# A change to a kernel

A Trainium2 kernel in raw Bass for eight cores. Each change is traced through the code before it is run; then its result is given, and at the end why.

## The inputs

From the reference program:

~~~python
kernel_name = 'mk_prb_d1_jaxref_r8_5e906a'
~~~

The reference program's inputs, by name, type and shape, before any split over the cores:

~~~text
L0_attn_x: float32 [2, 1024, 512]
L0_attn_Wq: float32 [512, 16, 32]
L0_attn_bq: float32 [16, 32]
L0_attn_Wk: float32 [512, 16, 8]
L0_attn_bk: float32 [16, 8]
L0_attn_Wv: float32 [512, 16, 8]
L0_attn_bv: float32 [16, 8]
L0_ffn_w1: float32 [1792, 512]
L0_ffn_w1_scale: float32 [14, 4]
L0_ffn_w3: float32 [1792, 512]
L0_ffn_w3_scale: float32 [14, 4]
L0_ffn_w2: float32 [512, 1792]
L0_ffn_w2_scale: float32 [4, 14]
~~~

## The kernel

This version passes the check below. Lines that stand in the diff are not repeated here, as marked.

~~~python
from contextlib import ExitStack
import concourse.bass as bass
from concourse import mybir
F32 = mybir.dt.float32
BF16 = mybir.dt.bfloat16
F32R = mybir.dt.float32r
ALU = mybir.AluOpType
ACT = mybir.ActivationFunctionType
AX = mybir.AxisListType
# ... lines 10 to 48 stand in the diff
        def sb(name, shape, dt=F32):
            return ctx.enter_context(nc.sbuf_tensor(name, shape, dt))
        def ps(name, shape):
            return ctx.enter_context(nc.psum_tensor(name, shape, F32))
        def sem(name):
            return ctx.enter_context(nc.semaphore(name))
        acc = sb("acc", [P, TILES, E])
        xn = sb("xn", [P, TILES, E])
        xT_hi = sb("xT_hi", [P, KB, T], F32R)
        xT_lo = sb("xT_lo", [P, KB, T], F32R)
        w_raw = sb("w_raw", [P, NBLK, MATS, E])
        gu_hi = sb("gu_hi", [P, GU_RING, 2, E], F32R)
        gu_lo = sb("gu_lo", [P, GU_RING, 2, E], F32R)
        dn_hi = sb("dn_hi", [P, DN_RING, E], F32R)
        dn_lo = sb("dn_lo", [P, DN_RING, E], F32R)
# ... lines 64 to 88 stand in the diff
        guess = sb("guess", [P, TILES])
        rstd = sb("rstd", [P, TILES])
        newton = sb("newton", [P, TILES])
        eps = sb("eps", [P, 1])
        warm = sb("warm", [P, 2])
        products = wq_raw[:].rearrange("p kb n -> p (kb n)")
        ps_g = ps("ps_g", [P, 2, BANK])
        ps_u = ps("ps_u", [P, 2, BANK])
        ps_y = ps("ps_y", [P, TILES, BANK])
# ... lines 98 to 119 stand in the diff
        def by_kb(w):
# ... lines 121 to 126 stand in the diff
                sp.dma_start(w_raw[:, n, GATE:UP + 1], w_all[n, :, GATE:UP + 1]).then_inc(gu_in[n], 16)
# ... lines 128 to 154 stand in the diff
            load_down(NBLK - 1)
            for i, (t, cols) in enumerate(OUT_PIECES):
                sp.wait_ge(acc_done, i + 1)
                sp.dma_start(out_tiles[t][:, cols], acc[:, t, cols]).then_inc(stored, 16)
# ... lines 159 to 181 stand in the diff
                parts = [(kb, a, w) for a, w in ((xT_hi, wq_hi), (xT_lo, wq_hi), (xT_hi, wq_lo)) for kb in range(KB)]
                pe.wait_ge(wq_hi_done, 1)
# ... lines 184 to 191 stand in the diff
                    if n >= 2:
                        pe.wait_ge(freed, n - 1)
                    pe.wait_ge(gu_hi_done, gu_count(n, m))
                    parts = [(kb, w, xt) for w, xt in ((gu_hi, xT_hi), (gu_hi, xT_lo), (gu_lo, xT_hi))
                             for kb in range(KB)]
                    for i, (kb, w, xt) in enumerate(parts):
                        if i == 2 * KB:
                            pe.wait_ge(gu_lo_done, gu_count(n, m))
# ... lines 200 to 250 stand in the diff
            def gate_up_hi(n):
                act.wait_ge(gu_scaled, gu_count(n, UP))
                if n >= GU_RING:
                    act.wait_ge(u_done, n - GU_RING + 1)
                nc.scalar.copy(gu_hi[:, n % GU_RING], w_raw[:, n, GATE:UP + 1]).then_inc(gu_hi_done, 1)
            def down_scale(n):
                act.wait_ge(dn_in[n], 16)
                for j in range(KB):
                    w = w_raw[:, n, DOWN, j * P:(j + 1) * P]
                    s = DOWN * KB + j
                    last = nc.scalar.mul(w, w, scale[:, n, s:s + 1])
                last.then_inc(dn_scaled_act, 1)
            def down_hi(n):
                if n in DN_SCALED_BY_ACT:
                    act.wait_ge(dn_scaled_act, upto(DN_SCALED_BY_ACT, n))
                else:
                    act.wait_ge(dn_scaled_dve, n + 1)
                if n >= DN_RING:
                    act.wait_ge(y_done, n - DN_RING + 1)
                nc.scalar.copy(dn_hi[:, n % DN_RING], w_raw[:, n, DOWN]).then_inc(dn_hi_done, 1)
            def move_queries():
                act.wait_ge(q_done, TILES)
                nc.scalar.copy(query[:], ps_y[:, :, 0:DH]).then_inc(q_moved, 1)
            def silu(n):
                act.wait_ge(g_done, n + 1)
                if n >= H_RING:
                    act.wait_ge(prod_done, n - H_RING + 1)
                nc.scalar.activation(gate[:, n % H_RING], ps_g[:, n % 2, 0:T], ACT.Silu).then_inc(silu_done, 1)
            def hidden_hi(n):
                act.wait_ge(prod_done, n + 1)
                if n >= H_RING:
                    act.wait_ge(y_done, n - H_RING + 1)
                nc.scalar.copy(h_hi[:, n % H_RING], ps_u[:, n % 2, 0:T]).then_inc(hhi_done, 1)
            act.wait_ge(eps_set, 1)
# ... lines 285 to 307 stand in the diff
                    act.wait_ge(exp_ready, 1)
                    nc.scalar.activation(scores[:], scores[:], ACT.Exp, scale=float(D) ** -0.5).then_inc(exp_done, 1)
# ... lines 310 to 316 stand in the diff
                for later in DN_SCALE_AT.get(n, []):
                    down_scale(later)
        @block.gpsimd
        def _(pool):
            def gate_up_lo(n):
                pool.wait_ge(gu_hi_done, gu_count(n, UP))
                nc.gpsimd.tensor_tensor(gu_lo[:, n % GU_RING], w_raw[:, n, GATE:UP + 1],
                                        gu_hi[:, n % GU_RING].bitcast(F32), ALU.subtract).then_inc(gu_lo_done, 1)
            def down_lo(n):
                pool.wait_ge(dn_hi_done, n + 1)
                nc.gpsimd.tensor_tensor(dn_lo[:, n % DN_RING], w_raw[:, n, DOWN], dn_hi[:, n % DN_RING].bitcast(F32),
# ... lines 328 to 336 stand in the diff
                    pool.wait_ge(gu_hi_done, gu_count(n, m))
                    nc.gpsimd.tensor_tensor(gu_lo[:, n, m], w_raw[:, n, m], gu_hi[:, n, m].bitcast(F32), ALU.subtract
                                            ).then_inc(gu_lo_done, 1)
            for n in range(NBLK):
                for later in SPLIT_AT.get(n, [])[:1]:
                    gate_up_lo(later)
                for later in DN_SPLIT_AT.get(n, []):
                    down_lo(later)
                for later in SPLIT_AT.get(n, [])[1:]:
                    gate_up_lo(later)
        @block.vector
        def _(dve):
            def layernorm_step(what, t):
# ... lines 350 to 361 stand in the diff
                    step = nc.vector.tensor_scalar(half_var[:, one], mean_var[:, t, 1:2], EPS, -0.5, ALU.add, ALU.mult)
                elif what == "guess":
                    dve.wait_ge(sqrt_done, t + 1)
# ... lines 365 to 376 stand in the diff
                nc.vector.tensor_scalar(xn[:, t], acc[:, t], mean_var[:, t, 0:1], rstd[:, t:t + 1],
                                        ALU.subtract, ALU.mult).then_inc(xn_done, 1)
# ... lines 379 to 385 stand in the diff
                    dve.wait_ge(gu_in[n], 16)
                if n == 0 and m == GATE:
                    dve.wait_ge(scale_copied, 1)
                w = by_kb(w_raw[:, n, m])
                nc.vector.tensor_tensor(w, w, scale_operand(scale_ps[:, n], m * KB, KB), ALU.mult
                                        ).then_inc(gu_scaled, 1)
            def scale_gate_up(n):
                dve.wait_ge(gu_in[n], 16)
                w = w_raw[:, n, GATE:UP + 1].rearrange("p m (kb n) -> p (m kb) n", kb=KB)
                nc.vector.tensor_tensor(w, w, scale_operand(scale_ps[:, n], 0, 2 * KB), ALU.mult).then_inc(gu_scaled, 1)
            def scale_down(n):
                dve.wait_ge(dn_in[n], 16)
                w = by_kb(w_raw[:, n, DOWN])
                nc.vector.tensor_tensor(w, w, scale_operand(scale_ps[:, n], DOWN * KB, KB), ALU.mult
                                        ).then_inc(dn_scaled_dve, 1)
            def hidden_product(n):
                dve.wait_ge(silu_done, n + 1)
                dve.wait_ge(u_done, n + 1)
                up = ps_u[:, n % 2, 0:T]
                nc.vector.tensor_tensor(up, gate[:, n % H_RING], up, ALU.mult).then_inc(prod_done, 1)
            def hidden_lo(n):
                dve.wait_ge(hhi_done, n + 1)
                if n >= H_RING:
                    dve.wait_ge(y_done, n - H_RING + 1)
                nc.vector.tensor_tensor(h_lo[:, n % H_RING], ps_u[:, n % 2, 0:T], h_hi[:, n % H_RING].bitcast(F32),
                                        ALU.subtract).then_inc(hlo_done, 1)
            def sum_query_weights():
                dve.wait_ge(wq_in, 16)
                nc.vector.tensor_reduce(wq_sum[:], wq_raw[:].rearrange("p kb (n r) -> p kb n r", r=REP), AX.X,
                                        ALU.add).then_inc(wq_summed, 1)
# ... lines 416 to 425 stand in the diff
                ins.then_inc(att_ops, 1)
            def att_wait():
# ... lines 428 to 445 stand in the diff
                                               k.unsqueeze(1).broadcast_to([P, D, D, HKV]), ALU.mult))
            def score_sums(t):
                att_wait()
                att_op(nc.vector.tensor_reduce(scores[:, t], deh, AX.X, ALU.add))
            def subtract_top():
                att_wait()
                att_op(nc.vector.tensor_reduce(top[:], scores[:], AX.X, ALU.max))
                att_wait()
                nc.vector.tensor_tensor(scores[:], scores[:], top[:].unsqueeze(3).broadcast_to([P, TILES, D, D]),
                                        ALU.subtract).then_inc(exp_ready, 1)
            def softmax_total():
                dve.wait_ge(exp_done, 1)
                att_op(nc.vector.tensor_reduce(total[:], scores[:], AX.X, ALU.add))
                att_wait()
                att_op(nc.vector.reciprocal(total[:], total[:]))
            def value_products(t):
                att_wait()
                v = ps_kv[:, t, DH:2 * DH].rearrange("p (e h) -> p h e", e=D)
                att_op(nc.vector.tensor_tensor(dhe, scores[:, t].unsqueeze(2).broadcast_to([P, D, HKV, D]),
                                               v.unsqueeze(1).broadcast_to([P, D, HKV, D]), ALU.mult))
            def value_sums(t):
                att_wait()
                att_op(nc.vector.tensor_reduce(att_out[:, t].rearrange("p (d h) -> p d h", d=D), dhe, AX.X, ALU.add))
            def add_attention():
                att_wait()
                o = att_out[:].rearrange("p t (d h) -> p t d h", d=D)
                att_op(nc.vector.tensor_tensor(o, o, total[:].unsqueeze(3).broadcast_to([P, TILES, D, HKV]), ALU.mult))
                att_wait()
                a = acc[:].rearrange("p t (n r) -> p t n r", r=REP)
# ... lines 475 to 483 stand in the diff
                6: [subtract_top],
                7: [softmax_total],
                8: [lambda: value_products(0)],
# ... lines 487 to 520 stand in the diff
           L0_ffn_w1, L0_ffn_w1_scale, L0_ffn_w3, L0_ffn_w3_scale, L0_ffn_w2, L0_ffn_w2_scale):
    import numpy as np
    import concourse.bacc as bacc
    from concourse.bass_utils import run_bass_kernel_spmd
# ... lines 525 to 530 stand in the diff
    inter, dim = w1.shape
# ... lines 532 to 541 stand in the diff
    nc = bacc.Bacc("TRN2", target_bir_lowering=False, num_devices=1)
    args = [nc.dram_tensor(name, a.shape, mybir.dt.from_np(a.dtype), kind="ExternalInput").ap()
            for name, a in in_maps[0].items()]
    out = nc.dram_tensor("out", x_parts[0].shape, F32, kind="ExternalOutput").ap()
    fused_block(nc, *args, out)
    result = run_bass_kernel_spmd(nc, in_maps, core_ids=list(range(CORES)))
    return np.stack([r["out"] for r in result.results]).reshape(x.shape)
~~~

## The check

Each version is built for the chip and then run in the instruction-level simulator with its race detector on. The run must end, and the outputs must be finite and agree with the reference within bounds. A version can fail by a data race, a semaphore race, a deadlock, NaN or inf, wrong values, a read of memory that it has not written, or a refusal by the build. The simulator fills memory that was never written with NaN and refuses most reads of bytes that still belong to an earlier tile.

## Change 1, to the kernel above

~~~diff
--- before.py
+++ after.py
@@ -10,39 +10,39 @@
 CORES = 8
 P = 128
 EPS = 1e-5
-WARM_UP = 10
+WARM_UP = 6
 GATE, UP, DOWN = 0, 1, 2
-def fused_block(nc: bass.Bass, x, wq, bq, wk, bk, wv, bv, w_all, scales, identity, out):
+def fused_block(nc: bass.Bass, x, rows, wq, wkv_all, w_all, out):
     T, E = x.shape
-    D, HKV = wk.shape[1], wk.shape[2]
-    H = wq.shape[2]
-    REP = H // HKV
+    NBLK, _, MATS, _ = w_all.shape
     KB = E // P
-    NBLK, _, MATS, _ = w_all.shape
     TILES = T // P
-    DH = D * HKV
+    DH = wkv_all.shape[3]
+    REP = wq.shape[2] // DH
+    HKV = 8
+    D = DH // HKV
     SCALES = MATS * KB
     BANK = 512
-    GU_RING, DN_RING, H_RING, DOWN_LAG = 4, 4, 3, 2
+    GU_RING, DN_RING, H_RING = 4, 4, 3
     LAST = NBLK - 1
+    BY_MATRIX = 3
     assert TILES == 2 and T <= BANK and DH == P and DH * REP == E == BANK and TILES * 2 * DH <= BANK
-    assert NBLK * SCALES <= BANK and NBLK > 8
+    assert NBLK * SCALES <= BANK and NBLK > 8 and rows.shape == (REP, 3 * DH + NBLK * SCALES)
+    SCALE_AT = {1: [3, 4], 2: [5, 6]} | {n: [n + 4] for n in range(3, NBLK - 4)}
+    SPLIT_AT = {1: [3], 2: [4, 5]} | {n: [n + 3] for n in range(3, NBLK - 3)}
+    DN_SCALE_AT = {2: [2], 3: [3, 4], 4: [5, 6]} | {n: [n + 2] for n in range(5, NBLK - 2)}
+    DN_SPLIT_AT = {1: [0], 2: [1], 3: [2], 4: [3, 4], 5: [5, 6]} | {n: [n + 1] for n in range(6, NBLK - 1)}
     DN_SCALED_BY_ACT = range(2, NBLK)
-    SCALE_AT = {0: [3], 1: [4, 5]} | {n: [n + 4] for n in range(2, NBLK - 4)}
-    SPLIT_AT = {1: [3, 4]} | {n: [n + 3] for n in range(2, NBLK - 3)}
-    DN_SCALE_AT = {1: [2], 2: [3], 3: [4], 4: [5, 6]} | {n: [n + 2] for n in range(5, NBLK - 2)}
-    DN_SPLIT_AT = {n: [n] for n in range(5)} | {5: [5, 6]} | {n: [n + 1] for n in range(6, NBLK - 1)}
+    DOWN_AT = {3: [0, 1]} | {n: [n - 2] for n in range(4, NBLK)}
     EXP_STEP = 7
-    LN_STEPS = [("stats 0", 0), ("stats 1", 0), ("moments", 0), ("stats 0", 1), ("half_var", 0), ("guess", 0),
-                ("newton", 0), ("stats 1", 1), ("rstd", 0), ("moments", 1), ("half_var", 1), ("guess", 1),
-                ("newton", 1), ("rstd", 1)]
-    HALVES = (slice(0, E // 2), slice(E // 2, E))
-    OUT_PIECES = [(0, slice(0, E)), (1, slice(0, 3 * E // 4)), (1, slice(3 * E // 4, E))]
+    LN_STEPS = [("stats", 0), ("moments", 0), ("half_var", 0), ("stats", 1), ("guess", 0), ("newton", 0), ("rstd", 0),
+                ("moments", 1), ("half_var", 1), ("guess", 1), ("newton", 1), ("rstd", 1)]
+    OUT_PIECES = [(0, slice(0, E)), (1, slice(0, E // 2)), (1, slice(E // 2, E))]
+    ROW_BQ, ROW_BKV, ROW_SCALES = slice(0, DH), slice(DH, 3 * DH), slice(3 * DH, 3 * DH + NBLK * SCALES)
     x_tiles = x.rearrange("(t p) e -> t p e", p=P)
     out_tiles = out.rearrange("(t p) e -> t p e", p=P)
     def upto(blocks, n):
         return sum(b <= n for b in blocks)
-    BY_MATRIX = 3
     def gu_count(n, m):
         return 2 * n + m + 1 if n < BY_MATRIX else BY_MATRIX + n + 1
     with ExitStack() as ctx:
@@ -64,25 +64,24 @@
         gate = sb("gate", [P, H_RING, T])
         h_hi = sb("h_hi", [P, H_RING, T], F32R)
         h_lo = sb("h_lo", [P, H_RING, T], F32R)
-        wq_raw = sb("wq_raw", [P, KB, D * H])
+        wq_raw = sb("wq_raw", [P, KB, DH * REP])
         wq_sum = sb("wq_sum", [P, KB, DH])
-        wkv = sb("wkv", [P, 2, KB, DH])
+        wkv = sb("wkv", [P, KB, 2, DH])
         wq_hi = sb("wq_hi", [P, KB, DH], F32R)
         wq_lo = sb("wq_lo", [P, KB, DH], F32R)
         wkv_hi = sb("wkv_hi", [P, KB, 2, DH], F32R)
         wkv_lo = sb("wkv_lo", [P, KB, 2, DH], F32R)
-        bq_raw = sb("bq_raw", [P, D * H])
-        bq_sum = sb("bq_sum", [P, DH])
-        bkv = sb("bkv", [P, 2 * DH])
+        row = sb("row", [REP, 3 * DH + NBLK * SCALES])
         scale = sb("scale", [P, NBLK, SCALES])
         warm_up = sb("warm_up", [P, BANK], BF16)
         ident = sb("ident", [P, P])
+        ones = sb("ones", [P, P])
         query = sb("query", [P, TILES, DH])
         scores = sb("scores", [P, TILES, D, D])
         top = sb("top", [P, TILES, D])
         total = sb("total", [P, TILES, D])
         att_out = sb("att_out", [P, TILES, DH])
-        stats = sb("stats", [P, TILES, 2, 6])
+        stats = sb("stats", [P, TILES, 6])
         mean_var = sb("mean_var", [P, TILES, 2])
         half_var = sb("half_var", [P, TILES])
         std = sb("std", [P, TILES])
@@ -98,22 +97,22 @@
         ps_kv = ps("ps_kv", [P, TILES, 2 * DH])
         ps_scale = ps("ps_scale", [P, BANK])
         scale_ps = ps_scale[:, 0:NBLK * SCALES].rearrange("p (n s) -> p n s", n=NBLK)
-        x_in = [[sem(f"x_in{t}_{half}") for half in range(2)] for t in range(TILES)]
+        x_in = [sem(f"x_in{t}") for t in range(TILES)]
         gu_in = [sem(f"gu_in{n}") for n in range(NBLK)]
         dn_in = [sem(f"dn_in{n}") for n in range(NBLK)]
-        wkv_in = [sem(s) for s in ("wk_in", "wv_in")]
-        scale_in, ident_in, wq_in, bias_in, stored = (
-            sem(s) for s in ("scale_in", "ident_in", "wq_in", "bias_in", "stored"))
-        warm_up_set, eps_set, ln_ops, sqrt_done, xn_done, t_done, xhi_done, xlo_done = (
-            sem(s) for s in ("warm_up_set", "eps_set", "ln_ops", "sqrt_done", "xn_done", "t_done", "xhi_done", "xlo_done"))
-        scale_copied = sem("scale_copied")
+        rows_in, wkv_in, wq_in, stored = (sem(s) for s in ("rows_in", "wkv_in", "wq_in", "stored"))
+        warm_up_set, eps_set, ones_set, ident_set, ln_ops, sqrt_done, xn_done, t_done, xhi_done, xlo_done = (
+            sem(s) for s in ("warm_up_set", "eps_set", "ones_set", "ident_set", "ln_ops", "sqrt_done", "xn_done", "t_done",
+                             "xhi_done", "xlo_done"))
+        scale_spread, scale_copied = (sem(s) for s in ("scale_spread", "scale_copied"))
         gu_scaled, gu_hi_done, gu_lo_done = (sem(s) for s in ("gu_scaled", "gu_hi_done", "gu_lo_done"))
         dn_scaled_dve, dn_scaled_act, dn_hi_done, dn_lo_done = (
             sem(s) for s in ("dn_scaled_dve", "dn_scaled_act", "dn_hi_done", "dn_lo_done"))
-        wkv_hi_done, wkv_lo_done, wq_summed, wq_hi_done, wq_lo_done, bq_summed = (
-            sem(s) for s in ("wkv_hi_done", "wkv_lo_done", "wq_summed", "wq_hi_done", "wq_lo_done", "bq_summed"))
-        g_done, u_done, silu_done, prod_done, hhi_done, hlo_done, y_done, acc_done = (
-            sem(s) for s in ("g_done", "u_done", "silu_done", "prod_done", "hhi_done", "hlo_done", "y_done", "acc_done"))
+        wkv_hi_done, wkv_lo_done, wq_summed, wq_hi_done, wq_lo_done = (
+            sem(s) for s in ("wkv_hi_done", "wkv_lo_done", "wq_summed", "wq_hi_done", "wq_lo_done"))
+        g_done, u_done, silu_done, prod_done, hhi_done, hlo_done, y_done, piece_done, acc_done = (
+            sem(s) for s in ("g_done", "u_done", "silu_done", "prod_done", "hhi_done", "hlo_done", "y_done", "piece_done",
+                             "acc_done"))
         kv_done, q_done, q_moved, att_ops, exp_ready, exp_done = (
             sem(s) for s in ("kv_done", "q_done", "q_moved", "att_ops", "exp_ready", "exp_done"))
         block = ctx.enter_context(nc.Block())
@@ -121,6 +120,7 @@
             return w.rearrange("p (kb n) -> p kb n", kb=KB)
         def scale_operand(scales_of_block, first, count):
             return scales_of_block[:, first:first + count].unsqueeze(2).broadcast_to([P, count, P])
+        KB_HALVES = (slice(0, KB // 2), slice(KB // 2, KB))
         @block.sync
         def _(sp):
             def load_gate_up(n):
@@ -128,27 +128,14 @@
             def load_down(n):
                 sp.dma_start(w_raw[:, n, DOWN], w_all[n, :, DOWN]).then_inc(dn_in[n], 16)
             for t in range(TILES):
-                for half, cols in enumerate(HALVES):
-                    sp.dma_start(acc[:, t, cols], x_tiles[t][:, cols]).then_inc(x_in[t][half], 16)
-            for m, w in enumerate((wk, wv)):
-                sp.dma_start(wkv[:, m], w.rearrange("(kb p) d h -> p kb (d h)", p=P)).then_inc(wkv_in[m], 16)
-            sp.dma_start(ident[:], identity).then_inc(ident_in, 16)
-            sp.dma_start(scale[:], scales.rearrange("(o n) s -> o n s", o=1).broadcast_to([P, NBLK, SCALES])
-                         ).then_inc(scale_in, 16)
-            load_gate_up(0)
-            load_gate_up(1)
-            sp.dma_start(wq_raw[:], wq.rearrange("(kb p) d h -> p kb (d h)", p=P)).then_inc(wq_in, 16)
-            load_gate_up(2)
+                sp.dma_start(acc[:, t], x_tiles[t]).then_inc(x_in[t], 16)
+            sp.dma_start(row[:], rows).then_inc(rows_in, 16)
+            sp.dma_start(wkv[:], wkv_all).then_inc(wkv_in, 16)
+            for n in range(3):
+                load_gate_up(n)
+            sp.dma_start(wq_raw[:], wq).then_inc(wq_in, 16)
             load_down(0)
-            sp.dma_start(bq_raw[:], bq.rearrange("(o d) h -> o (d h)", o=1).broadcast_to([P, D * H])
-                         ).then_inc(bias_in, 16)
-            sp.dma_start(bkv[:, 0:DH], bk.rearrange("(o d) h -> o (d h)", o=1).broadcast_to([P, DH])
-                         ).then_inc(bias_in, 16)
-            sp.dma_start(bkv[:, DH:], bv.rearrange("(o d) h -> o (d h)", o=1).broadcast_to([P, DH])
-                         ).then_inc(bias_in, 16)
-            load_gate_up(3)
-            load_down(1)
-            for n in range(4, NBLK):
+            for n in range(3, NBLK):
                 load_gate_up(n)
                 load_down(n - 2)
             load_down(NBLK - 2)
@@ -159,23 +146,45 @@
             sp.wait_ge(stored, 16 * len(OUT_PIECES))
         @block.tensor
         def _(pe):
+            def warm(count):
+                for _i in range(count):
+                    pe.matmul(ps_g[:, 0, :], warm_up[:, 0:P], warm_up[:], start=True, stop=True)
             def transpose_tile(t):
                 pe.wait_ge(xn_done, t + 1)
                 for kb in range(KB):
-                    last = pe.transpose(ps_y[:, t, kb * P:(kb + 1) * P], xn[:, t, kb * P:(kb + 1) * P], ident[:])
+                    last = pe.transpose(ps_u[:, t, kb * P:(kb + 1) * P], xn[:, t, kb * P:(kb + 1) * P], ident[:])
                 last.then_inc(t_done, 1)
-            def keys_values(t):
+            def key_value_bias():
+                pe.wait_ge(rows_in, 16)
+                pe.wait_ge(ones_set, 1)
+                pe.matmul(ps_kv[:], ones[0:REP, :], row[:, ROW_BKV].unsqueeze(1).broadcast_to([REP, TILES, 2 * DH]),
+                          start=True, stop=False)
+            def spread_scales():
+                pe.matmul(ps_scale[:, 0:NBLK * SCALES], ones[0:REP, :], row[:, ROW_SCALES], start=True, stop=True
+                          ).then_inc(scale_spread, 1)
+            def query_bias():
+                for t in range(TILES):
+                    pe.matmul(ps_y[:, t, 0:DH], ones[0:REP, :], row[:, ROW_BQ], start=True, stop=False)
+            def keys_values_hi(t):
                 cols = slice(t * P, (t + 1) * P)
-                parts = [(kb, a, w) for a, w in ((xT_hi, wkv_hi), (xT_lo, wkv_hi), (xT_hi, wkv_lo)) for kb in range(KB)]
                 pe.wait_ge(xhi_done, t + 1)
-                pe.wait_ge(wkv_hi_done, 2)
-                for i, (kb, a, w) in enumerate(parts):
-                    if i == KB:
-                        pe.wait_ge(xlo_done, t + 1)
-                    if i == 2 * KB:
-                        pe.wait_ge(wkv_lo_done, 2)
-                    last = pe.matmul(ps_kv[:, t, :], a[:, kb, cols], w[:, kb].rearrange("p m n -> p (m n)"),
-                                     start=(i == 0), stop=(i == len(parts) - 1))
+                for kb in range(KB):
+                    if t == 0 and kb % 2 == 0:
+                        pe.wait_ge(wkv_hi_done, kb // 2 + 1)
+                    pe.matmul(ps_kv[:, t, :], xT_hi[:, kb, cols], wkv_hi[:, kb].rearrange("p m n -> p (m n)"),
+                              start=False, stop=False)
+                pe.wait_ge(xlo_done, t + 1)
+                for kb in range(KB):
+                    pe.matmul(ps_kv[:, t, :], xT_lo[:, kb, cols], wkv_hi[:, kb].rearrange("p m n -> p (m n)"),
+                              start=False, stop=False)
+            def keys_values_lo():
+                for half, kbs in enumerate(KB_HALVES):
+                    pe.wait_ge(wkv_lo_done, half + 1)
+                    for t in range(TILES):
+                        for kb in range(kbs.start, kbs.stop):
+                            last = pe.matmul(ps_kv[:, t, :], xT_hi[:, kb, t * P:(t + 1) * P],
+                                             wkv_lo[:, kb].rearrange("p m n -> p (m n)"), start=False,
+                                             stop=kb == KB - 1 and t == TILES - 1)
                 last.then_inc(kv_done, 1)
             def queries(t):
                 cols = slice(t * P, (t + 1) * P)
@@ -184,8 +193,8 @@
                 for i, (kb, a, w) in enumerate(parts):
                     if i == 2 * KB:
                         pe.wait_ge(wq_lo_done, 1)
-                    last = pe.matmul(ps_y[:, t, 0:DH], a[:, kb, cols], w[:, kb, :],
-                                     start=(i == 0), stop=(i == len(parts) - 1))
+                    last = pe.matmul(ps_y[:, t, 0:DH], a[:, kb, cols], w[:, kb, :], start=False,
+                                     stop=(i == len(parts) - 1))
                 last.then_inc(q_done, 1)
             def gate_up(n):
                 for m, ps_m, done, freed in ((GATE, ps_g, g_done, silu_done), (UP, ps_u, u_done, hlo_done)):
@@ -200,51 +209,68 @@
                         last = pe.matmul(ps_m[:, n % 2, 0:T], w[:, n % GU_RING, m, kb * P:(kb + 1) * P], xt[:, kb, :],
                                          start=(i == 0), stop=(i == len(parts) - 1))
                     last.then_inc(done, 1)
+            def down_parts(n):
+                hi, lo = h_hi[:, n % H_RING], h_lo[:, n % H_RING]
+                w_hi, w_lo = dn_hi[:, n % DN_RING], dn_lo[:, n % DN_RING]
+                return [(hi, w_hi), (hi, w_lo), (lo, w_hi)]
+            def down_tile(n, t, cols=slice(0, E), first=False, final=False):
+                for i, (h, w) in enumerate(down_parts(n)):
+                    last = pe.matmul(ps_y[:, t, cols], h[:, t * P:(t + 1) * P], w[:, cols], start=first and i == 0,
+                                     stop=final and i == 2)
+                return last
+            def wait_down(n):
+                pe.wait_ge(dn_lo_done, n + 1)
+                pe.wait_ge(hlo_done, n + 1)
             def down(n):
                 if n == 0:
                     pe.wait_ge(q_moved, 1)
-                pe.wait_ge(dn_lo_done, n + 1)
-                pe.wait_ge(hlo_done, n + 1)
-                hi, lo = h_hi[:, n % H_RING], h_lo[:, n % H_RING]
-                w_hi, w_lo = dn_hi[:, n % DN_RING], dn_lo[:, n % DN_RING]
-                parts = [(hi, w_hi), (hi, w_lo), (lo, w_hi)]
-                if n < LAST:
-                    for t in range(TILES):
-                        for i, (h, w) in enumerate(parts):
-                            last = pe.matmul(ps_y[:, t, :], h[:, t * P:(t + 1) * P], w, start=(n == 0 and i == 0),
-                                             stop=False)
-                    last.then_inc(y_done, 1)
-                else:
-                    for t, cols in OUT_PIECES:
-                        for i, (h, w) in enumerate(parts):
-                            last = pe.matmul(ps_y[:, t, cols], h[:, t * P:(t + 1) * P], w[:, cols], start=False,
-                                             stop=(i == len(parts) - 1 and cols.stop == E))
-                        last.then_inc(y_done, 1)
+                wait_down(n)
+                for t in range(TILES):
+                    last = down_tile(n, t, first=n == 0)
+                last.then_inc(y_done, 1)
+            def last_downs():
+                wait_down(LAST - 1)
+                down_tile(LAST - 1, 0)
+                wait_down(LAST)
+                for t, cols in OUT_PIECES:
+                    if t == 1 and cols.start == 0:
+                        down_tile(LAST - 1, 1)
+                    down_tile(LAST, t, cols, final=cols.stop == E).then_inc(piece_done, 1)
             pe.wait_ge(warm_up_set, 1)
-            for i in range(WARM_UP):
-                pe.matmul(ps_g[:, 0, :], warm_up[:, 0:P], warm_up[:], start=True, stop=True)
-            pe.wait_ge(ident_in, 16)
+            warm(WARM_UP)
+            key_value_bias()
+            pe.wait_ge(ident_set, 1)
+            transpose_tile(0)
+            spread_scales()
+            query_bias()
+            warm(2)
+            transpose_tile(1)
             for t in range(TILES):
-                transpose_tile(t)
-            for t in range(TILES):
-                keys_values(t)
+                keys_values_hi(t)
+            keys_values_lo()
             for n in range(NBLK):
                 gate_up(n)
-                if n == 1:
+                if n == 2:
                     for t in range(TILES):
                         queries(t)
-                if DOWN_LAG <= n < LAST:
-                    down(n - DOWN_LAG)
-            for n in range(LAST - DOWN_LAG, NBLK):
-                down(n)
+                for earlier in DOWN_AT.get(n, []):
+                    down(earlier)
+            last_downs()
         @block.scalar
         def _(act):
             def square_root(t):
                 act.wait_ge(ln_ops, LN_STEPS.index(("moments", t)) + 1)
                 nc.scalar.activation(std[:, t:t + 1], mean_var[:, t, 1:2], ACT.Sqrt, bias=eps[:]).then_inc(sqrt_done, 1)
+            def key_value_weights_hi(half):
+                act.wait_ge(wkv_in, 16)
+                kbs = KB_HALVES[half]
+                nc.scalar.copy(wkv_hi[:, kbs], wkv[:, kbs]).then_inc(wkv_hi_done, 1)
             def x_hi(t):
                 act.wait_ge(t_done, t + 1)
-                nc.scalar.copy(xT_hi[:, :, t * P:(t + 1) * P], by_kb(ps_y[:, t, :])).then_inc(xhi_done, 1)
+                nc.scalar.copy(xT_hi[:, :, t * P:(t + 1) * P], by_kb(ps_u[:, t, :])).then_inc(xhi_done, 1)
+            def copy_scales():
+                act.wait_ge(scale_spread, 1)
+                nc.scalar.copy(scale[:], scale_ps).then_inc(scale_copied, 1)
             def matrix_hi(n, m):
                 act.wait_ge(gu_scaled, gu_count(n, m))
                 nc.scalar.copy(gu_hi[:, n, m], w_raw[:, n, m]).then_inc(gu_hi_done, 1)
@@ -285,23 +311,23 @@
             nc.scalar.activation(warm[:, 0:1], eps[:], ACT.Sqrt, bias=eps[:])
             for t in range(TILES):
                 square_root(t)
-                act.wait_ge(wkv_in[t], 16)
-                nc.scalar.copy(wkv_hi[:, :, t], wkv[:, t]).then_inc(wkv_hi_done, 1)
-            act.wait_ge(scale_in, 16)
-            nc.scalar.copy(scale_ps, scale[:]).then_inc(scale_copied, 1)
-            for t in range(TILES):
-                x_hi(t)
-            for n in range(2):
-                for m in (GATE, UP):
-                    matrix_hi(n, m)
+            key_value_weights_hi(0)
+            x_hi(0)
+            key_value_weights_hi(1)
+            copy_scales()
+            x_hi(1)
+            matrix_hi(0, GATE)
             nc.scalar.activation(warm[:, 1:2], eps[:], ACT.Silu)
-            act.wait_ge(wq_summed, 1)
-            nc.scalar.copy(wq_hi[:], wq_sum[:]).then_inc(wq_hi_done, 1)
+            matrix_hi(0, UP)
+            matrix_hi(1, GATE)
+            matrix_hi(1, UP)
             for n in range(NBLK):
                 silu(n)
                 if n == 0:
                     matrix_hi(2, GATE)
                     matrix_hi(2, UP)
+                    act.wait_ge(wq_summed, 1)
+                    nc.scalar.copy(wq_hi[:], wq_sum[:]).then_inc(wq_hi_done, 1)
                 for later in SPLIT_AT.get(n, [])[:1]:
                     gate_up_hi(later)
                 if n == EXP_STEP:
@@ -310,7 +336,7 @@
                 for later in DN_SPLIT_AT.get(n, []):
                     down_hi(later)
                 hidden_hi(n)
-                if n == 1:
+                if n == 2:
                     move_queries()
                 for later in SPLIT_AT.get(n, [])[1:]:
                     gate_up_hi(later)
@@ -328,9 +354,14 @@
                                         ALU.subtract).then_inc(dn_lo_done, 1)
             nc.gpsimd.memset(warm_up[:], 0.0).then_inc(warm_up_set, 1)
             nc.gpsimd.memset(eps[:], EPS).then_inc(eps_set, 1)
-            for m in range(2):
-                pool.wait_ge(wkv_hi_done, m + 1)
-                nc.gpsimd.tensor_tensor(wkv_lo[:, :, m], wkv[:, m], wkv_hi[:, :, m].bitcast(F32), ALU.subtract
+            nc.gpsimd.memset(ones[:], 1.0).then_inc(ones_set, 1)
+            pool.wait_ge(ones_set, 1)
+            nc.gpsimd.affine_select(ident[:], ones[:], pattern=[[-1, P]], base=0, channel_multiplier=1,
+                                    compare_op=ALU.is_equal, fill=0.0).then_inc(ident_set, 1)
+            pool.wait_ge(xn_done, TILES)
+            for half, kbs in enumerate(KB_HALVES):
+                pool.wait_ge(wkv_hi_done, half + 1)
+                nc.gpsimd.tensor_tensor(wkv_lo[:, kbs], wkv[:, kbs], wkv_hi[:, kbs].bitcast(F32), ALU.subtract
                                         ).then_inc(wkv_lo_done, 1)
             for n in range(BY_MATRIX):
                 for m in (GATE, UP):
@@ -350,12 +381,11 @@
                 def after(*steps):
                     dve.wait_ge(ln_ops, max(LN_STEPS.index((step, t)) + 1 for step in steps))
                 one = slice(t, t + 1)
-                if what in ("stats 0", "stats 1"):
-                    half = int(what[-1])
-                    dve.wait_ge(x_in[t][half], 16)
-                    step = nc.vector.bn_stats(stats[:, t, half], acc[:, t, HALVES[half]])
+                if what == "stats":
+                    dve.wait_ge(x_in[t], 16)
+                    step = nc.vector.bn_stats(stats[:, t], acc[:, t])
                 elif what == "moments":
-                    after("stats 0", "stats 1")
+                    after("stats")
                     step = nc.vector.bn_aggr(mean_var[:, t], stats[:, t])
                 elif what == "half_var":
                     after("moments")
@@ -365,12 +395,11 @@
                     step = nc.vector.reciprocal(guess[:, one], std[:, one])
                 elif what == "newton":
                     after("half_var", "guess")
-                    step = nc.vector.scalar_tensor_tensor(out=newton[:, one], in0=guess[:, one], scalar=guess[:, one],
-                                                          in1=half_var[:, one], op0=ALU.mult, op1=ALU.mult)
+                    step = nc.vector.tensor_scalar(newton[:, one], guess[:, one], guess[:, one], half_var[:, one],
+                                                   ALU.mult, ALU.mult)
                 elif what == "rstd":
                     after("newton")
-                    step = nc.vector.scalar_tensor_tensor(out=rstd[:, one], in0=newton[:, one], scalar=1.5,
-                                                          in1=guess[:, one], op0=ALU.add, op1=ALU.mult)
+                    step = nc.vector.tensor_scalar(rstd[:, one], newton[:, one], 1.5, guess[:, one], ALU.add, ALU.mult)
                 step.then_inc(ln_ops, 1)
             def normalize(t):
                 dve.wait_ge(ln_ops, LN_STEPS.index(("rstd", t)) + 1)
@@ -379,7 +408,7 @@
             def x_lo(t):
                 dve.wait_ge(xhi_done, t + 1)
                 cols = slice(t * P, (t + 1) * P)
-                nc.vector.tensor_tensor(xT_lo[:, :, cols], by_kb(ps_y[:, t, :]), xT_hi[:, :, cols].bitcast(F32),
+                nc.vector.tensor_tensor(xT_lo[:, :, cols], by_kb(ps_u[:, t, :]), xT_hi[:, :, cols].bitcast(F32),
                                         ALU.subtract).then_inc(xlo_done, 1)
             def scale_matrix(n, m):
                 if m == GATE:
@@ -416,10 +445,6 @@
             def query_weights_lo():
                 dve.wait_ge(wq_hi_done, 1)
                 nc.vector.tensor_tensor(wq_lo[:], wq_sum[:], wq_hi[:].bitcast(F32), ALU.subtract).then_inc(wq_lo_done, 1)
-            def sum_query_bias():
-                dve.wait_ge(bias_in, 48)
-                nc.vector.tensor_reduce(bq_sum[:], bq_raw[:].rearrange("p (n r) -> p n r", r=REP), AX.X, ALU.add
-                                        ).then_inc(bq_summed, 1)
             att = [0]
             def att_op(ins):
                 att[0] += 1
@@ -428,18 +453,12 @@
                 dve.wait_ge(att_ops, att[0])
             deh = products.rearrange("p (d e h) -> p d e h", d=D, e=D)
             dhe = products.rearrange("p (d h e) -> p d h e", d=D, h=HKV)
-            def key_value_bias():
-                dve.wait_ge(kv_done, TILES)
-                dve.wait_ge(bias_in, 48)
-                att_op(nc.vector.tensor_tensor(ps_kv[:], ps_kv[:],
-                                               bkv[:].unsqueeze(1).broadcast_to([P, TILES, 2 * DH]), ALU.add))
-            def query_bias():
-                dve.wait_ge(q_moved, 1)
-                dve.wait_ge(bq_summed, 1)
-                att_op(nc.vector.tensor_tensor(query[:], query[:], bq_sum[:].unsqueeze(1).broadcast_to([P, TILES, DH]),
-                                               ALU.add))
             def key_products(t):
-                att_wait()
+                if t == 0:
+                    dve.wait_ge(kv_done, 1)
+                    dve.wait_ge(q_moved, 1)
+                else:
+                    att_wait()
                 q = query[:, t].rearrange("p (d h) -> p d h", d=D)
                 k = ps_kv[:, t, 0:DH].rearrange("p (e h) -> p e h", e=D)
                 att_op(nc.vector.tensor_tensor(deh, q.unsqueeze(2).broadcast_to([P, D, D, HKV]),
@@ -475,9 +494,9 @@
                 att_op(nc.vector.tensor_tensor(a, a, att_out[:].unsqueeze(3).broadcast_to([P, TILES, DH, REP]),
                                                ALU.add))
             after_step = {
-                0: [lambda: scale_down(1)],
-                1: [sum_query_bias, key_value_bias],
-                2: [query_bias, lambda: key_products(0)],
+                0: [query_weights_lo, lambda: scale_down(0)],
+                1: [lambda: scale_down(1)],
+                2: [lambda: key_products(0)],
                 3: [lambda: score_sums(0)],
                 4: [lambda: key_products(1)],
                 5: [lambda: score_sums(1)],
@@ -487,34 +506,31 @@
                 9: [lambda: value_sums(0)],
                 10: [lambda: value_products(1)],
                 11: [lambda: value_sums(1)],
-                13: [add_attention],
+                12: [add_attention],
             }
             for what, t in LN_STEPS:
                 layernorm_step(what, t)
-                if (what, t) == ("moments", 1):
+                if (what, t) == ("rstd", 0):
                     normalize(0)
             normalize(1)
             x_lo(0)
             scale_matrix(0, GATE)
             x_lo(1)
-            scale_matrix(0, UP)
-            scale_matrix(1, GATE)
-            scale_matrix(1, UP)
+            for n, m in ((0, UP), (1, GATE), (1, UP), (2, GATE), (2, UP)):
+                scale_matrix(n, m)
             sum_query_weights()
-            scale_matrix(2, GATE)
-            scale_matrix(2, UP)
-            query_weights_lo()
-            scale_down(0)
             for n in range(NBLK):
                 hidden_product(n)
-                for later in SCALE_AT.get(n, []):
+                for later in SCALE_AT.get(n, [])[:1]:
                     scale_gate_up(later)
                 hidden_lo(n)
+                for later in SCALE_AT.get(n, [])[1:]:
+                    scale_gate_up(later)
                 for piece in after_step.get(n, []):
                     piece()
             att_wait()
             for i, (t, cols) in enumerate(OUT_PIECES):
-                dve.wait_ge(y_done, LAST + max(j for j, piece in enumerate(OUT_PIECES) if piece[0] == t) + 1)
+                dve.wait_ge(piece_done, i + 1)
                 nc.vector.tensor_tensor(acc[:, t, cols], acc[:, t, cols], ps_y[:, t, cols], ALU.add
                                         ).then_inc(acc_done, 1)
 def kernel(L0_attn_x, L0_attn_Wq, L0_attn_bq, L0_attn_Wk, L0_attn_bk, L0_attn_Wv, L0_attn_bv,
@@ -525,6 +541,9 @@
     def rows_first(w):
         n, k = w.shape
         return w.reshape(n // P, P, k // P, P).transpose(0, 3, 2, 1).reshape(n // P, P, k)
+    def k_blocks(w):
+        w = np.asarray(w)
+        return w.reshape(w.shape[0] // P, P, -1).transpose(1, 0, 2)
     x = np.asarray(L0_attn_x)
     x_parts = x.reshape(CORES, -1, x.shape[-1])
     w1, w3, w2 = (np.asarray(w) for w in (L0_ffn_w1, L0_ffn_w3, L0_ffn_w2))
@@ -532,10 +551,14 @@
     w_all = np.stack([rows_first(w1), rows_first(w3), w2.T.reshape(inter // P, P, dim)], axis=2)
     scales = np.concatenate([np.asarray(L0_ffn_w1_scale), np.asarray(L0_ffn_w3_scale),
                              np.asarray(L0_ffn_w2_scale).T], axis=1)
+    bq, bk, bv = (np.asarray(b).reshape(-1) for b in (L0_attn_bq, L0_attn_bk, L0_attn_bv))
+    kv = bk.size
+    rows = np.zeros((bq.size // kv, 3 * kv + scales.size), np.float32)
+    rows[:, :kv] = bq.reshape(kv, -1).T
+    rows[0, kv:] = np.concatenate([bk, bv, scales.reshape(-1)])
     shared = {
-        "wq": L0_attn_Wq, "bq": L0_attn_bq, "wk": L0_attn_Wk, "bk": L0_attn_bk,
-        "wv": L0_attn_Wv, "bv": L0_attn_bv, "w_all": w_all, "scales": scales,
-        "identity": np.eye(P, dtype=np.float32),
+        "rows": rows, "wq": k_blocks(L0_attn_Wq), "wkv_all": np.stack([k_blocks(L0_attn_Wk), k_blocks(L0_attn_Wv)], axis=2),
+        "w_all": w_all,
     }
     shared = {name: np.ascontiguousarray(a) for name, a in shared.items()}
     in_maps = [{"x": np.ascontiguousarray(part), **shared} for part in x_parts]
~~~

### Trace

1. Hunks in order.
 - Header: WARM_UP 6; new input shapes; HKV fixed at 8; new SCALE_AT, SPLIT_AT, DN_SCALE_AT, DN_SPLIT_AT and DOWN_AT; `LN_STEPS` has 12 entries; `OUT_PIECES` cuts tile 1 at E/2.
 - Buffers: `wkv` becomes [P,KB,2,DH]; `row` and `ones` are new; `stats` shrinks; bias buffers go.
 - Semaphores: `rows_in`, one `wkv_in`, `ones_set`, `ident_set`, `scale_spread`, `piece_done`.
 - SP: fewer, packed loads.
 - PE: biases and scales through ones-matmuls, transposes into `ps_u`, split key/value passes, `down_tile` and `last_downs`.
 - ACT: halves of `wkv_hi`, `copy_scales` from PSUM, `wq_hi` and `move_queries` moved.
 - Pool: `ones`, `affine_select`, halves of `wkv_lo`.
 - DVE: layernorm steps, removed bias adds, reordered scaling, and a final wait on `piece_done, i + 1`.
 - Host: `rows`, `k_blocks`, stacked `wkv_all`.

2. Shapes. The assert gives DH = 128, E = 512, KB = 4, REP = 4. The old `dhe` view over 2048 elements forces D = 16, so HKV = 8 is consistent. `rows[:, :kv] = bq.reshape(kv, -1).T` gives [4,128], and ones over 4 partitions sum the four heads of each group, as the old `bq_sum` did. Row 0 alone holds bk, bv and scales, in ROW_BKV then ROW_SCALES order. The dict order x, rows, wq, wkv_all, w_all matches the signature. Values agree.

3. PSUM layout. `ps_g` 2 banks, `ps_u` 2, `ps_y` 2, `ps_kv` 1, `ps_scale` 1: 8 banks, unchanged. Does moving the transposes into `ps_u` collide with `gate_up(0)`? UP of block 0 writes `ps_u[:, 0]` with no `freed` wait. Before it, PE passes `pe.wait_ge(xlo_done, t + 1)` for both t, and `x_lo` follows `xhi_done`. Both readers of both banks have finished. Closed.

4. Accumulation bits. `key_value_bias` starts the `ps_kv` bank once over 512 columns; all later writes use `start=False`, so they add. `query_bias` starts each `ps_y` bank at columns 0:128, and nothing touches these banks until `queries` at n = 2 with `start=False`. `down(0)` comes at n = 3 after `q_moved`, with `start=first and i == 0` over all 512 columns. The sums are right.

5. Identity and scales. `affine_select` keeps 1.0 where p - i = 0, after `pool.wait_ge(ones_set, 1)`; PE waits on `ident_set`. `spread_scales` has passed `rows_in` and `ones_set` in queue order. ACT writes `scale` and later reads it in `down_scale(2)`: is that same-engine read ordered? ACT first passes `act.wait_ge(gu_scaled, ...)`, whose first increment follows DVE's `dve.wait_ge(scale_copied, 1)`. The chain orders it, and also keeps ACT and DVE out of `ps_scale` together.

6. Layernorm. The steps count stats0=1, moments0=2, half_var0=3, stats1=4, guess0=5, newton0=6, rstd0=7, moments1=8, up to rstd1=12. Newton is g·g·half_var, then (newton+1.5)·g: the same formula. Both scalar pointers are fp32. `normalize(0)` waits for 7. Closed.

7. Key/value halves. `wkv_hi_done` is 1 for kb 0,1 and 2 for kb 2,3, as PE waits. `kv_done` now reaches 1, and `key_products(0)` waits for 1. It also waits `q_moved`, after which the queries have read `wq_hi`/`wq_lo`, hence the summing read of `wq_raw` is finished before products overwrite it.

8. Deadlock, first trips. DVE scales six matrices and sums wq; ACT at n = 0 does silu, block 2 splits, then `wq_hi`, then `hidden_hi(0)`. DVE's `query_weights_lo` follows. At n = 1 ACT wants `gu_scaled` 7 for block 3, issued by DVE right after `hidden_product(1)`. At n = 2 it wants block 4 (DVE trip 1, after `hidden_lo`) and `down_hi(1)` (dve count 2, trip 1). Then `move_queries` waits for `q_done` 2, issued after `gate_up(2)`; block 5 is scaled inside DVE trip 2. No cycle.

9. Middle and end. `hidden_hi(3)` needs `y_done` 1 from PE at n = 3; `down(0)` needs `q_moved`, passed by ACT at n = 2. `down_hi(6)` at n = 5 needs `y_done` 3, from `down(2)` at PE n = 4. `DOWN_AT` covers blocks through LAST-2, so `y_done` ends at LAST-1; `hidden_hi(LAST)` needs only LAST-2, and `down_hi(LAST)` LAST-3. Every scaled and split list ends at NBLK-1. No hang.

10. Last pieces. The old wait was `LAST + max(j ... piece[0] == t) + 1`, holding DVE until every piece of a tile was written. The new wait is `dve.wait_ge(piece_done, i + 1)`.
 - i = 0: `piece_done` 1; DVE reads `ps_y` tile 0 while PE writes tile 1: different banks.
 - i = 1: `piece_done` 2 comes from `down_tile(LAST, 1, 0:256)`. DVE then reads `ps_y[:, 1, 0:256]`.
 - PE at once issues `down_tile(LAST, 1, 256:512)`: three matmuls into `ps_y[:, 1, 256:512]`.
 Each tile of `ps_y` is one 2 KiB bank, so both touch the same bank on all four quadrants.

11. Does a line order the DVE read and those PE writes? PE has no wait after `wait_down(LAST)`; DVE waits only for 2, and the third increment is `piece_done` 3. Nothing does. The Trainium skill's page "PSUM — Partial Sum Buffer" says a TensorE write and a VectorE read on one bank and quadrant collide even at disjoint columns, with bad read data. Could DVE be too late to overlap? Its tile-0 add starts at count 1, alongside six PE matmuls (three of 512 columns, three of 256), so it is near done at count 2, with three matmuls still to run. Overlap is likely, and lack of order is certain.

12. Weighing. Setup, values, ring counts and waits hold. The remaining place is the tile 1 output: disjoint bytes but one bank, unordered between PE and DVE on every schedule. The forecast is a PSUM bank conflict reported near the end of the run. The residual doubt is whether the detector judges by bank rather than by bytes.

Verdict before the run: it fails with a data race (chance of passing: 14 in 100).

### Result

The version failed with a data race.

~~~text
PsumBankConflict: PSUM bank conflict (core 0): DVE READ(ps_y) and the earlier PE WRITE(ps_y) both use PSUM bank 5, partitions 0-31, and nothing orders them: the earlier instruction is PE instruction #491 and engine DVE is only synchronized with PE instructions through #488.
Prior Instruction I-711 :  PE Matmult out=[dt.float32@ps_y_set+768:[[1024, 128], [1, 256]]] in=[dt.float32r@dn_hi_set+768:[[2048, 128], [1, 256]], dt.float32r@h_lo_set+384:[[768, 128], [1, 128]]] start_tensor_calc=False stop_tensor_calc=True tile_size=(128, 128) tile_position=(0, 0)  update:S[piece_done]++1
Current Instruction I-1219 : DVE TensorTensor wait:S[piece_done]>=2 out=[dt.float32@acc_set+512:[[1024, 128], [1, 256]]] in=[dt.float32@acc_set+512:[[1024, 128], [1, 256]], dt.float32@ps_y_set+512:[[1024, 128], [1, 256]]] op=AluOpType.add  update:S[acc_done]++1
~~~

## Trying a fix

Steps 10 and 11 found this. The read from `ps_y_set+512` waits for `piece_done` 2; PE instruction #491 writes `ps_y_set+768` in the same bank and raises the count to 3. DVE is synchronized only through #488, so #489 to #491 are unordered.

~~~diff
--- before.py
+++ after.py
@@ -531,5 +531,5 @@
             att_wait()
             for i, (t, cols) in enumerate(OUT_PIECES):
-                dve.wait_ge(piece_done, i + 1)
+                dve.wait_ge(piece_done, max(j for j, piece in enumerate(OUT_PIECES) if piece[0] == t) + 1)
                 nc.vector.tensor_tensor(acc[:, t, cols], acc[:, t, cols], ps_y[:, t, cols], ALU.add
                                         ).then_inc(acc_done, 1)
~~~

The waits become 1, 3 and 3. Tile 0 is still read early from its own bank, while both tile 1 adds start after the last PE write to theirs. PE raises `piece_done` three times without waiting for these adds, so no cycle can form. The output stores keep their counts. The remaining risk is a wrong value or an end-of-run fault hidden behind this report, which seems small. Chance of passing: 93 in 100.

The patched version passed the check.

The run confirms the cause and cures the fault: both tile 1 adds now follow PE's last write to their bank. The patched version was not run on a chip. It gives up the first tile 1 add running beside the third piece's matmuls, which was the conflict itself. The increment to 2 now releases nothing alone, yet tile 1 still uses two column pieces on PE. The printed code shows no other place to mend.

## Why change 1 failed

Two engines must not use one PSUM bank and quadrant at once, whatever the columns. The Trainium skill's page "PSUM — Partial Sum Buffer" states this, and the run's message reports such a pair: a DVE read and a PE write at disjoint columns of bank 5, with nothing to order them. Before the change, the wait took `max(j ...)` over the pieces of a tile, so DVE read tile 1 only after PE's last write to it.

On a chip, by the same page, an actual overlap raises `PSUM_COLLISION`, status 1004, and mostly corrupts the read.

The trace in hindsight. The forecast of the change was right, and steps 10 and 11 decided it. Step 11's "Overlap is likely" is a timing estimate that the result does not measure; the finding rests on the missing order. Step 12's doubt, "whether the detector judges by bank rather than by bytes", is settled: it judges by bank. The pass of the patched version, which leaves the setup, value and ring code untouched, supports the closings of steps 2 to 9 in the simulator only.

To carry over. When a wait for a whole PSUM tile is changed to a wait per column piece, check whether the producer still writes other columns of the same bank and quadrant after the increment that releases the reader. Disjoint columns do not separate TensorE from VectorE.
